# A change to a kernel

A Trainium2 kernel in raw Bass. Each change is traced through the code before it is run; then its result is given, and at the end why.

## The inputs

The reference program's inputs, by name, type and shape:

~~~text
L0_attn_x: float32 [4, 1024, 128]
L0_attn_W_in: float32 [128, 512]
L0_attn_conv_w: float32 [256, 4]
L0_attn_conv_b: float32 [256]
L0_attn_W_xproj: float32 [256, 40]
L0_attn_W_dt: float32 [8, 256]
L0_attn_b_dt: float32 [256]
L0_attn_A_log: float32 [256, 16]
L0_attn_D: float32 [256]
L0_attn_W_out: float32 [256, 128]
L0_ffn_wg: float32 [128, 8]
L0_ffn_w1: float32 [8, 128, 512]
L0_ffn_b1: float32 [8, 512]
L0_ffn_w2: float32 [8, 512, 128]
L0_ffn_b2: float32 [8, 128]
L1_attn_Wq: float32 [128, 128]
L1_attn_Wk: float32 [128, 128]
L1_attn_Wv: float32 [128, 128]
L1_attn_Wo: float32 [128, 128]
L1_attn_Wf1: float32 [128, 8]
L1_attn_Wf2: float32 [8, 128]
L1_attn_Wg1: float32 [128, 8]
L1_attn_Wg2: float32 [8, 128]
L1_attn_norm_weight: float32 [128]
L1_ffn_phi_w: float32 [2048, 128]
L1_ffn_phi_b: float32 [2048]
L1_ffn_expert_w: float32 [64, 128, 128]
L1_ffn_expert_b: float32 [64, 128]
~~~

## The kernel

This version passes the check below. Parts that the changes do not touch are left out, as marked.

~~~python
from contextlib import ExitStack
import numpy as np
import concourse.bass as bass
from concourse import mybir
F32 = mybir.dt.float32
BF16 = mybir.dt.bfloat16
U32 = mybir.dt.uint32
ALU = mybir.AluOpType
ACT = mybir.ActivationFunctionType
AX = mybir.AxisListType.X
P = 128
CHUNK = 512
EPS = 1e-5
LOWEST = -3.0e38
BATCH, TIME, D = 4, 1024, 128
TOKENS = BATCH * TIME
TILES = TOKENS // P
PER_BATCH = TIME // P
HALVES = TIME // CHUNK
CHUNKS = TOKENS // CHUNK
# ... lines 21 to 31 left out
HEADS, HD = 16, 8
NEXP, PSLOT = 64, 32
SOFT = NEXP * PSLOT
ST = SOFT // P
EPT = P // PSLOT
NH = NEXP // 2
UNITS = 2 * TILES
RING = 4
# ... lines 40 to 44 left out
def build(nc, a, out, disp, ytok):
    with ExitStack() as ctx:
# ... lines 47 to 49 left out
        def sem(name):
            if name not in sems:
                sems[name] = ctx.enter_context(nc.semaphore(name))
            return sems[name]
        def ds(start, size):
            return bass.ds(start, size)
        def repeat(eng, n, body):
            body(0, True)
            with eng.Fori(1, n) as i:
                body(i, False)
        X = sb("X", [P, TILES, D])
# ... lines 61 to 132 left out
        cut = Cut()
        cut.at = ARENA - 9 * SOFT // 2 - 2 * D
# ... lines 135 to 142 left out
        cut = Cut()
# ... lines 144 to 161 left out
        cut = Cut()
# ... lines 163 to 171 left out
        cut.at = pre
# ... lines 173 to 176 left out
        cut.at = pre
# ... lines 178 to 180 left out
        NW = 4
        dA = cut([DT, TIME])
        w = cut([NW, TIME])
        dlt = [delta, delta2]
        cut = Cut()
# ... lines 186 to 188 left out
        g_s = cut([BATCH, TIME])
        og = cut([BATCH, TIME])
# ... lines 191 to 193 left out
        kv = cut([NW, TIME])
        nrm = cut([2, CHUNK])
        head_sum = cut([HD, P])
        Wvv = cut([HD, P])
        cut = Cut()
        We = cut([NEXP, D])
        Yt = cut([ST, D])
# ... lines 201 to 204 left out
        eb = cut([ST, D])
# ... lines 206 to 211 left out
        cut.at = NEXP * D
# ... lines 213 to 216 left out
        cut.at = ring_at
# ... lines 218 to 222 left out
        cut.at = combine_at
        Ec = cut([2, ST, CHUNK])
# ... lines 225 to 230 left out
        def pbank(i, n=1):
            return ps[:, i, :] if n == 1 else ps[:, i:i + n, :].rearrange("p a b -> p (a b)")
        def over(t, n):
            return t.unsqueeze(2).to_broadcast([t.shape[0], t.shape[1], n])
        def below(i, n):
            return isinstance(i, int) and i < n
        def dispatch_loop(eng, units):
            units(0)
            units(1)
            with eng.Fori(2, UNITS // RING - 1) as i:
                units(i)
            units(UNITS // RING - 1)
        def stage_end(eng, k):
            eng.drain().then_inc(sem("stage"), 1)
            eng.wait_ge(sem("stage"), ENGINES * (k + 1))
# ... lines 246 to 260 left out
        def _(sp_):
            for b in range(BATCH):
                sp_.dma_start(X[:, PER_BATCH * b:PER_BATCH * (b + 1), :],
                              a["L0_attn_x"][b].rearrange("(j p) d -> p j d", p=P)).then_inc(sem(f"x_in{b}"), 16)
            for dst, src in loads[0]:
                sp_.dma_start(dst, src).then_inc(sem("consts0"), 16)
            def clear(m):
                for t, name in ((disp[m], "disp_zero"), (ytok[m], "ytok_zero")):
                    width = t.shape[1]
                    sp_.dma_start(t.rearrange("(p a) d -> p a d", p=P),
                                  zero[:, 0:width].unsqueeze(1).to_broadcast([P, SLOTS // P, width])).then_inc(sem(name), 16)
            sp_.wait_ge(sem("zeroed"), 1)
            clear(0)
            for dst, src in loads[1]:
                sp_.dma_start(dst, src).then_inc(sem("consts1"), 16)
            stage_end(sp_, 0)
            def experts(m, k):
                dsp = disp[m].rearrange("(e c j p) d -> p (e c) j d", c=EC, j=PER_CHUNK, p=P)
                def weights(e, b):
                    sp_.dma_start(w1s[:, b, :], a["L0_ffn_w1"][ds(e, 1), :, :].rearrange("a d h -> (a d) h"))\
                        .then_inc(sem(f"w_in{b}"), 16)
                    sp_.dma_start(w2s[:, b, :, :], a["L0_ffn_w2"][ds(e, 1), :, :].rearrange("a (k p) d -> p (a k) d", p=P))\
# ... lines 283 to 285 left out
                for g in range(TILES // PUT):
                    sp_.wait_ge(sem(f"put{g}"), 16 * K * PUT * (m + 1))
                def pair(i, first, last=False):
                    for p in range(2):
                        for c in range(EC):
                            if not (first and p == 0):
                                sp_.wait_ge(sem("d_T"), 16 * m + 4 * i + 2 * p + c - 1)
                                sp_.wait_ge(sem("y_at"), 16 * m + 4 * i + 2 * p + c - 1)
                            sp_.dma_start(dtile[:, c, :, :], dsp[:, ds(4 * i + 2 * p + c, 1), :, :].rearrange("p a j d -> p (a j) d"))\
                                .then_inc(sem(f"d_in{c}"), 16)
                        if not (first and p == 0) and not (last and p == 1):
                            sp_.wait_ge(sem("l2"), 16 * m + 4 * i + 2 * p)
                            weights(2 * i + p + 1, 1 - p)
                pair(0, True)
                with sp_.Fori(1, E // 2 - 1) as i:
                    pair(i, False)
                pair(E // 2 - 1, False, True)
                for c in range(EC):
                    sp_.wait_ge(sem(f"y_put{c}"), 16 * PER_CHUNK * E * (m + 1))
                yv = ytok[m].rearrange("(t p q) d -> p t q d", p=P, q=K)
                for g in range(TILES // GROUP):
                    sp_.dma_start(yg[:, GROUP * g:GROUP * (g + 1), :, :], yv[:, GROUP * g:GROUP * (g + 1), :, :])\
                        .then_inc(sem(f"got{g}"), 16)
                stage_end(sp_, k + 1)
            experts(0, 0)
# ... lines 311 to 330 stand in the diff
            pool.memset(mean_w[:, :], 1.0 / P).then_inc(sem("ones"), 1)
            pool.memset(ones64[:, :], 1.0).then_inc(sem("ones"), 1)
            pool.memset(eps[:, :], EPS).then_inc(sem("ones"), 1)
            stage_end(pool, 0)
            def experts(m, k):
# ... lines 336 to 354 left out
                repeat(pool, E, store)
                stage_end(pool, k + 1)
            experts(0, 0)
            def mamba(b, first):
                for n in range(DS):
                    for d in range(DT):
# ... lines 361 to 364 left out
                        if not (first and u < NW):
                            hold(pool, sem("ysum"), 32 * b + u + 1 - NW)
                        pool.tensor_tensor(w[:, u % NW, :], dtu[:, d, :], Bs[:, n % 2, :], ALU.mult)\
                            .then_inc(sem("dBu"), 1)
            repeat(pool, BATCH, mamba)
            stage_end(pool, 2)
            experts(1, 2)
            def soft(s, k):
                base = UNITS * s
                def normalise(u, r):
                    hold(pool, sem("rD"), u + 1)
                    if not below(u, RING):
                        hold(pool, sem("slotX"), u + 1 - RING)
                    pool.tensor_tensor(Dd[:, r, :].rearrange("p (n q) -> p n q", q=PSLOT),
                                       Ed[:, r, :].rearrange("p (n q) -> p n q", q=PSLOT),
                                       over(rD[:, r, :], PSLOT), ALU.mult).then_inc(sem("Dd"), 1)
                def shift(u, r):
                    hold(pool, sem("mD"), u + 1)
                    if not below(u, RING):
                        hold(pool, sem("Dd"), u + 1 - RING)
                    pool.tensor_tensor(Ed[:, r, :].rearrange("p (n q) -> p n q", q=PSLOT),
                                       Lc[:, r, :].rearrange("p (n q) -> p n q", q=PSLOT),
                                       over(mD[:, r, :], PSLOT), ALU.subtract).then_inc(sem("Es"), 1)
                def units(i):
                    for r in range(RING):
                        u = base + RING * i + r
                        shift(u, r)
                        if not below(RING * i + r, 2):
                            normalise(u - 2, (r - 2) % RING)
                dispatch_loop(pool, units)
# ... lines 395 to 401 stand in the diff
                    hold(pool, sem("kv_scan"), HD * b + v + 1)
                    pool.tensor_tensor(kv[:, v % NW, :], q_s[:, ds(b, 1), :].rearrange("p a t -> p (a t)"), kv[:, v % NW, :],
                                       ALU.mult).then_inc(sem("qS"), 1)
            repeat(pool, BATCH, gla)
            stage_end(pool, 6)
            soft(1, 6)
        @block.scalar
        def _(act):
            chain = Chain(act, "act_chain")
            act.preload_act_table_set("natural_log_exp_and_others")
            def ln_scale(n, c):
                hold(act, sem("ln_var"), 8 * n + c + 1)
                act.activation(ln_s[:, 6, ds(4 * c, 4)], ln_s[:, 5, ds(4 * c, 4)], ACT.Ln).then_inc(sem("ln_ln"), 1)
                hold(act, sem("ln_ln"), 8 * n + c + 1)
                act.activation(ln_s[:, 7, ds(4 * c, 4)], ln_s[:, 6, ds(4 * c, 4)], ACT.Exp, scale=-0.5)\
                    .then_inc(sem("ln_rstd"), 1)
            def ln_copies(n, b, h, bank):
                c = 2 * b + h
                if n in KEPT:
                    hold(act, sem("ln_x"), 8 * n + c + 1)
                    act.activation(XN[:, ds(4 * c, 4), 0:D], stage[:, h, :].rearrange("p (j d) -> p j d", d=D),
                                   ACT.Copy).then_inc(sem("ln_keep"), 1)
                hold(act, sem("ln_T"), 8 * n + c + 1)
                act.activation(XT[:, ds(b, 1), CONV_PAD + CHUNK * h:CONV_PAD + CHUNK * (h + 1)].rearrange("p a t -> p (a t)"),
                               pbank(bank), ACT.Copy).then_inc(sem("ln_XT"), 1)
            for c in range(CHUNKS):
                ln_scale(0, c)
                if c:
                    ln_copies(0, (c - 1) // 2, (c - 1) % 2, 0)
            ln_copies(0, BATCH - 1, 1, 0)
            stage_end(act, 0)
            def experts(m, k):
# ... lines 434 to 444 left out
                def chunks(i, first, last=False):
                    for p in range(2):
                        for c in range(EC):
# ... lines 448 to 453 left out
                            if not (last and p == 1 and c == EC - 1):
                                evac_T(v + 1, 1 - c)
                chunks(0, True)
                with act.Fori(1, E // 2 - 1) as i:
# ... lines 458 to 460 left out
                for c in range(CHUNKS):
                    ln_scale(n, c)
                    if c:
                        ln_copies(n, (c - 1) // 2, (c - 1) % 2, 0)
                ln_copies(n, BATCH - 1, 1, 0)
                stage_end(act, k + 1)
            experts(0, 0)
            act.preload_act_table(ACT.Silu)
            def project(b, first):
                for h in range(HALVES):
# ... lines 471 to 477 left out
                    for d in range(DT):
                        hold(act, sem("u_sb"), DT * v + d + 1)
                        if not below(v, 1):
# ... lines 481 to 498 left out
            repeat(act, BATCH, project)
# ... lines 500 to 504 left out
            def softplus(b, first, last=False):
                for h in range(HALVES):
                    v = 2 * b + h
                    more = not (last and h == 1)
# ... lines 509 to 522 left out
            with act.Fori(1, BATCH - 1) as i:
# ... lines 524 to 541 left out
            repeat(act, BATCH, scan_in)
            for c in range(CHUNKS):
                ln_scale(2, c)
                if c:
                    ln_copies(2, (c - 1) // 2, (c - 1) % 2, 6)
            ln_copies(2, BATCH - 1, 1, 6)
            stage_end(act, 2)
            experts(1, 2)
            def soft(s, k):
                base = UNITS * s
                def copy_xt(t, r):
                    if not below(t, 2):
# ... lines 554 to 556 left out
                def copy_xn(t, r):
                    if not below(t, 2):
# ... lines 559 to 561 left out
                def copy_L(u, r):
                    hold(act, sem("L"), base + u + 1)
                    if not below(u, RING):
# ... lines 565 to 567 left out
                def units(i):
                    last = isinstance(i, int) and i == UNITS // RING - 1
                    for r in range(RING):
                        u = RING * i + r
                        if not (last and r == RING - 1):
                            copy_L(u + 1, (r + 1) % RING)
                        if r % 2 == 0:
                            if not last:
                                copy_xt(2 * i + 2 + r // 2, r // 2)
                            if not below(u, 1):
# ... lines 578 to 598 left out
                for h in range(2):
                    hold(act, sem("slot_n"), 2 * s + h + 1)
                    act.activation(slotA[:, 1024 * h:1024 * (h + 1)], slotA[:, 1024 * h:1024 * (h + 1)], ACT.Tanh)\
                        .then_inc(sem("slot_t"), 1)
                stage_end(act, k + 1)
# ... lines 604 to 610 stand in the diff
                            hold(act, sem("yT_ps"), v - 1)
                        act.activation(Ec[:, c, t, :], pbank(t % 4), ACT.Exp, bias=phi_bc[:, t:t + 1])\
                            .then_inc(sem("Ec"), 1)
                def finish(v):
                    hold(act, sem("Z"), v + 1)
                    act.activation(lnz, pbank(4), ACT.Ln).then_inc(sem("lnz"), 1)
                    hold(act, sem("lnz"), v + 1)
                    act.activation(Rz, lnz, ACT.Exp, scale=-1.0).then_inc(sem("Rz"), 1)
                def copy_y(v):
                    hold(act, sem("yT_ps"), v + 1)
                    act.activation(yT, pbank(5), ACT.Copy).then_inc(sem("yT"), 1)
                base = CHUNKS * s
                exp_T(base, 0, True)
                finish(base)
                exp_T(base + 1, 1, True)
                copy_y(base)
                finish(base + 1)
                with act.Fori(1, CHUNKS // 2) as i:
# ... lines 629 to 644 stand in the diff
                for h in range(HALVES):
                    v = 2 * b + h
                    hold(act, sem("low_ps"), v + 1)
                    act.activation(low[0:HD, 0, :], pbank(2)[0:HD, :], ACT.Copy).then_inc(sem("low"), 1)
                    act.activation(low[0:HD, 1, :], pbank(3)[0:HD, :], ACT.Copy).then_inc(sem("low"), 1)
# ... lines 650 to 654 left out
                    for j, t in enumerate((f_s, g_s)):
# ... lines 656 to 658 left out
            repeat(act, BATCH, gla_in)
            act.preload_act_table_set("natural_log_exp_and_others")
            def square(v, b, h, early):
                if not early:
                    hold(act, sem("ms"), v - 1)
                act.activation(sq[:, h, :], og[:, ds(b, 1), CHUNK * h:CHUNK * (h + 1)].rearrange("p a t -> p (a t)"), ACT.Square)\
                    .then_inc(sem("sq"), 1)
# ... lines 666 to 671 stand in the diff
                    if not (first and h == 0):
                        hold(act, sem("nrm"), v)
# ... lines 674 to 690 stand in the diff
        def _(dve):
            chain = Chain(dve, "dve_chain")
            dve.memset(zero[:, :], 0.0).then_inc(sem("zeroed"), 1)
            chain(dve.memset(XT[:, :, 0:CONV_PAD], 0.0))
            def ln_statistics(n, c):
                v = 8 * n + c
                for j in range(PER_CHUNK):
                    ins = dve.bn_stats(stats[:, ds(4 * c + j, 1), :].rearrange("p a b -> p (a b)"),
                                       X[:, ds(4 * c + j, 1), :].rearrange("p a b -> p (a b)"))
# ... lines 700 to 703 left out
                dve.tensor_tensor(two_mean, even(1), odd(1), ALU.add)
                dve.tensor_tensor(gap, even(1), odd(1), ALU.subtract)
                dve.tensor_tensor(m2, even(2), odd(2), ALU.add).then_inc(sem("ln_step"), 1)
                dve.wait_ge(sem("ln_step"), 3 * v + 2)
                dve.scalar_tensor_tensor(gap2, gap, 0.25, gap, ALU.mult, ALU.mult)
                dve.tensor_scalar(mean, two_mean, 0.5, None, ALU.mult)
                dve.tensor_scalar(var0, m2, 1.0 / D, EPS, ALU.mult, ALU.add).then_inc(sem("ln_step"), 1)
                dve.wait_ge(sem("ln_step"), 3 * v + 3)
                dve.tensor_tensor(var, var0, gap2, ALU.add).then_inc(sem("ln_var"), 1)
            def ln_apply(n, c, h):
                v = 8 * n + c
                dve.wait_ge(sem("ln_rstd"), v + 1)
                if not (isinstance(v, int) and v < 2):
                    dve.wait_ge(sem("ln_T"), v - 1)
                    if n in KEPT and not (isinstance(c, int) and c < 2):
                        dve.wait_ge(sem("ln_keep"), 8 * KEPT.index(n) + c - 1)
                for j in range(PER_CHUNK):
                    t = 4 * c + j
                    ins = dve.tensor_scalar(stage[:, h, D * j:D * (j + 1)], X[:, ds(t, 1), :].rearrange("p a d -> p (a d)"),
                                            ln_s[:, 8, ds(t, 1)], ln_s[:, 7, ds(t, 1)], ALU.subtract, ALU.mult)
                ins.then_inc(sem("ln_x"), 1)
            for c in range(CHUNKS):
# ... lines 726 to 728 left out
                if c:
                    ln_apply(0, c - 1, (c - 1) % 2)
            ln_apply(0, CHUNKS - 1, 1)
            dve.wait_ge(sem("consts0"), 16 * len(loads[0]))
            chain(dve.tensor_copy(tri[:, :], tri_f))
            def derive():
# ... lines 735 to 743 left out
                for j in range(3):
                    chain(dve.tensor_copy(part, rest))
                    if j == 0:
                        chain(dve.tensor_scalar(acc, part, ident[0:3, 0:1], None, ALU.mult))
                    else:
                        chain(dve.scalar_tensor_tensor(acc, part, ident[0:3, j:j + 1], acc, ALU.mult, ALU.add))
# ... lines 750 to 753 left out
            stage_end(dve, 0)
            def experts(m, k):
# ... lines 756 to 759 left out
                for q, top in enumerate((m1, m2)):
# ... lines 761 to 763 left out
                    chain(dve.tensor_tensor(g8[1], g8[0], revb, ALU.mult))
# ... lines 765 to 767 left out
                    if q == 0:
                        chain(dve.scalar_tensor_tensor(g8[2], mask[:, 0, :].rearrange("p (t e) -> p t e", e=E), LOWEST, lg,
                                                       ALU.mult, ALU.add))
# ... lines 771 to 773 left out
                chain(dve.tensor_scalar(den, e2, 1.0, None, ALU.add))
                chain(dve.reciprocal(gt1, den))
                chain(dve.tensor_tensor(gt2, e2, gt1, ALU.mult))
# ... lines 777 to 782 left out
                for e in range(E):
                    ins = dve.tensor_tensor_scan(iv[:, :, e], ones64[:, :], tv[:, :, e], 0.0, ALU.mult, ALU.add)
                chain(ins)
                chain(dve.tensor_tensor(tmp, incl, total, ALU.subtract))
                chain(dve.tensor_tensor(loc, tmp, inside, ALU.add))
                chain(dve.tensor_tensor(tmp, loc, mask.rearrange("p a b -> p (a b)"), ALU.mult))
                place, ok, lc, base, slot, far = g64[0:6]
                chain(dve.tensor_reduce(place, tmp.rearrange("p (t e) -> p t e", e=E), AX, ALU.add))
                chain(dve.tensor_scalar(ok, place, CAP + 0.5, None, ALU.is_lt))
                okv = ok.rearrange("p (a b) -> p a b", b=TILES)
                for q, g in enumerate((gt1, gt2)):
                    chain(dve.scalar_tensor_tensor(gate[:, q, :], g, 0.5, okv[:, q, :], ALU.mult, ALU.mult))
                chain(dve.tensor_scalar(lc, place, float(CAP), -1.0, ALU.min, ALU.add))
                chain(dve.tensor_scalar(base, rank.rearrange("p a b -> p (a b)"), -float(CAP), float(SLOTS), ALU.mult, ALU.add))
                chain(dve.tensor_tensor(slot, base, lc, ALU.add))
                chain(dve.tensor_scalar(far, ok, -FAR, FAR, ALU.mult, ALU.add))
                chain(dve.tensor_copy(XN[:, :, D], row_id[:, :]))
                dve.tensor_tensor(put_at, far, slot, ALU.add).then_inc(sem("slots"), 1)
                if m == 0:
                    derive()
                for g in range(TILES // PUT):
                    dve.wait_ge(sem(f"put{g}"), 16 * PUT * (K * m + 1))
                    ids = XN[:, PUT * g:PUT * (g + 1), D]
                    dve.tensor_scalar(ids, ids, 1.0, None, ALU.add).then_inc(sem("second"), 1)
                sbase = 16 * m
                def places(v, c, loaded, used):
                    rows = dtile[:, c, :, D]
                    dve.wait_ge(sem(f"d_in{c}"), 16 * loaded)
                    if not below(v, 1):
                        dve.wait_ge(sem("y_at"), v)
                    if not below(used, 1):
                        dve.wait_ge(sem(f"y_put{c}"), 16 * PER_CHUNK * used)
                    dve.tensor_scalar(empty, rows, 0.5, FAR, ALU.is_lt, ALU.mult).then_inc(sem("empty"), 1)
                    dve.wait_ge(sem("empty"), v + 1)
                    dve.scalar_tensor_tensor(y_at[:, PER_CHUNK * c:PER_CHUNK * (c + 1)], rows, -1.0, empty, ALU.add, ALU.add)\
                        .then_inc(sem("y_at"), 1)
                def chunks(i, first):
                    for p in range(2):
                        for c in range(EC):
                            r = 4 * i + 2 * p + c
                            v = sbase + r
                            for hb in (1, 3):
                                dve.wait_ge(sem("l1"), HB * v + hb + 1)
                                dve.tensor_scalar(hT[:, c, hb, :], pbank(2 + hb),
                                                  b1[:, ds(2 * i + p, 1), hb:hb + 1].rearrange("p a b -> p (a b)"), 0.0,
                                                  ALU.add, ALU.max).then_inc(sem("hT_dve"), 1)
# ... lines 829 to 832 left out
                def add_bias(v, c, e, stored):
                    dve.wait_ge(sem("l2"), v + 1)
                    if not below(stored, 1):
                        dve.wait_ge(sem(f"y_put{c}"), 16 * PER_CHUNK * stored)
                    dve.tensor_tensor(yo[:, c, :, :], pbank(6 + c).rearrange("p (j d) -> p j d", d=D),
                                      b2[:, ds(e, 1), :].to_broadcast([P, PER_CHUNK, D]), ALU.add).then_inc(sem("y_out"), 1)
# ... lines 839 to 866 left out
            def project(b, first):
                for h in range(HALVES):
                    v = 2 * b + h
                    for j in range(1, DCONV):
                        for d in range(DT):
                            dve.wait_ge(sem(f"tap{d}"), 3 * v + j)
                            dve.scalar_tensor_tensor(cacc[:, d, :], tap(d, h, j), conv_w[:, d, j:j + 1], cacc[:, d, :],
                                                     ALU.mult, ALU.add).then_inc(sem(f"conv{d}" if j == DCONV - 1 else f"tap{d}"), 1)
# ... lines 875 to 878 left out
            def deltas(b, first):
                for h in range(HALVES):
                    v = 2 * b + h
                    for d in range(DT):
                        dve.wait_ge(sem("sp1"), DT * v + d + 1)
                        dve.tensor_scalar(sp_relu[:, h, d, :], pbank(DT * h + d), b_dt[:, d:d + 1], 0.0, ALU.add, ALU.max)\
# ... lines 885 to 887 left out
                    for d in range(DT):
                        dve.tensor_tensor(dlt[d][:, ds(b * TIME + CHUNK * h, CHUNK)], sp_relu[:, h, d, :], sp_ln[:, h, d, :],
                                          ALU.add).then_inc(sem("delta"), 1)
            repeat(dve, BATCH, deltas)
# ... lines 892 to 896 left out
            def steps_times_u(b):
                for d in range(DT):
                    ins = dve.tensor_tensor(dtu[:, d, :], dlt[d][:, ds(b * TIME, TIME)],
                                            uc[:, d, ds(b, 1), :].rearrange("p a t -> p (a t)"), ALU.mult)
                ins.then_inc(sem("dtu"), 1)
            def scans(b, first, last=False):
# ... lines 903 to 906 left out
                def scale(u):
# ... lines 908 to 910 left out
                    dve.tensor_tensor(w[:, u % NW, :], w[:, u % NW, :], Cs[:, n % 2, :], ALU.mult).then_inc(sem("hC"), 1)
                for u in range(DT * DS):
# ... lines 913 to 915 left out
                    dve.tensor_tensor_scan(w[:, u % NW, :], dA[:, d, :], w[:, u % NW, :], 0.0, ALU.mult, ALU.add)\
                        .then_inc(sem("scan"), 1)
                    scale(u)
                if not last:
# ... lines 920 to 922 left out
                for d in range(DT):
                    ins = dve.scalar_tensor_tensor(ub(d), ub(d), D_skip[:, d:d + 1], pbank(4 + 2 * d, 2), ALU.mult, ALU.add)
                ins.then_inc(sem("yD"), 1)
                dve.wait_ge(sem("yD"), b + 1)
                for d in range(DT):
                    ins = dve.tensor_tensor(ub(d), ub(d), zb(d), ALU.mult)
# ... lines 929 to 931 left out
            with dve.Fori(1, BATCH - 1) as i:
                scans(i, False)
            scans(BATCH - 1, False, True)
            for c in range(CHUNKS):
                dve.wait_ge(sem("m_out"), c + 1)
                xb = X[:, 4 * c:4 * (c + 1), :]
                chain(dve.tensor_tensor(xb, xb, pbank(c % 4).rearrange("p (j d) -> p j d", d=D), ALU.add))
                dve.nop().then_inc(sem("m_add"), 1)
                ln_statistics(2, c)
                if c:
                    ln_apply(2, c - 1, (c - 1) % 2)
            ln_apply(2, CHUNKS - 1, 1)
            stage_end(dve, 2)
            experts(1, 2)
            def soft(s, k):
                base = UNITS * s
                def maxima(u, t, r):
                    dve.wait_ge(sem("Lc"), u + 1)
                    if not below(u, RING):
# ... lines 951 to 955 left out
                def sums(u, r):
                    dve.wait_ge(sem("Ed"), u + 1)
                    dve.tensor_reduce(sD[:, r, :], Ed[:, r, :].rearrange("p (n q) -> p n q", q=PSLOT), AX, ALU.add)\
# ... lines 959 to 961 left out
                def units(i):
                    for r in range(RING):
                        u = base + RING * i + r
                        maxima(u, 2 * i + r // 2, r)
                        if not below(RING * i + r, 1):
# ... lines 967 to 975 left out
                chain(dve.tensor_scalar(mCs[:, :, 0:PSLOT], mxC[:, 0, :, :], -1.0, None, ALU.mult))
                dve.scalar_tensor_tensor(mCs[:, :, PSLOT:2 * PSLOT], mxC[:, 0, :, :], -1.0, mCs[:, :, 0:PSLOT],
                                         ALU.mult, ALU.subtract).then_inc(sem("mCs"), 1)
# ... lines 979 to 982 left out
                for h in range(2):
                    dve.wait_ge(sem("slot_r"), 2 * s + h + 1)
                    dve.tensor_tensor(slotA[:, 1024 * h:1024 * (h + 1)], slotA[:, 1024 * h:1024 * (h + 1)],
                                      slotB[:, 1024 * h:1024 * (h + 1)], ALU.mult).then_inc(sem("slot_n"), 1)
                for g in range(4):
# ... lines 988 to 990 left out
                    dve.tensor_tensor(Yt[:, 4 * g:4 * (g + 1), :], pbank(4 + g).rearrange("p (s h) -> p s h", h=D),
                                      eb[:, 4 * g:4 * (g + 1), :], ALU.add).then_inc(sem("Yt"), 1)
                stage_end(dve, k + 1)
                base = CHUNKS * s
                def normalise(v, c):
                    dve.wait_ge(sem("Ec"), ST * (v + 1))
                    ec = Ec[:, c, :, :]
                    for j, (dst, lo, hi) in enumerate(((t8, ec[:, 0:8, :], ec[:, 8:16, :]), (t4, t8[:, 0:4, :], t8[:, 4:8, :]),
# ... lines 999 to 1001 left out
                        dve.tensor_tensor(dst, lo, hi, ALU.add).then_inc(sem("tree"), 1)
                    dve.wait_ge(sem("Rz"), v + 1)
                    dve.tensor_tensor(ec, ec, Rz.unsqueeze(1).to_broadcast([P, ST, CHUNK]), ALU.mult).then_inc(sem("C"), 1)
                def residual(v, i2, c):
                    dve.wait_ge(sem("y_tok"), v + 1)
                    xb = X[:, ds(8 * i2 + 4 * c, 4), :]
                    dve.scalar_tensor_tensor(xb, pbank(6).rearrange("p (j d) -> p j d", d=D), 0.5, xb, ALU.mult, ALU.add)\
                        .then_inc(sem("s_add"), 1)
                    if s == 0:
                        dve.wait_ge(sem("s_add"), v + 1)
# ... lines 1012 to 1015 left out
                with dve.Fori(1, CHUNKS // 2) as i:
                    if s == 0:
                        ln_apply(4, 2 * i - 2, 0)
                    normalise(base + 2 * i, 0)
                    residual(base + 2 * i - 1, i - 1, 1)
                    if s == 0:
# ... lines 1022 to 1032 stand in the diff
                                      Wv[:, :].rearrange("p (h v) -> p h v", v=HD)[:, :, v:v + 1].to_broadcast([P, HEADS, HD]))
            ins.then_inc(sem("Wvv"), 1)
            def gla_in(b, first):
                for h in range(HALVES):
                    v = 2 * b + h
                    for j, (t, c) in enumerate(((q_s, float(HD) ** -0.5), (k_s, 1.0))):
                        dve.wait_ge(sem("qk_sig"), 2 * v + j + 1)
                        dve.scalar_tensor_tensor(t[:, ds(b, 1), CHUNK * h:CHUNK * (h + 1)].rearrange("p a t -> p (a t)"),
                                                 pbank(j), c, sg[:, j, :], ALU.mult, ALU.mult).then_inc(sem("qk"), 1)
            with dve.Fori(0, BATCH) as i:
# ... lines 1043 to 1068 stand in the diff
                xb = X[:, ds(4 * v, 4), :]
# ... lines 1070 to 1079 stand in the diff
                    dve.scalar_tensor_tensor(nrm[:, h, :], og[:, ds(b, 1), CHUNK * h:CHUNK * (h + 1)].rearrange("p a t -> p (a t)"),
                                             norm_w[:, 0:1], rms[:, 1, :], ALU.mult, ALU.mult).then_inc(sem("nrm"), 1)
                    if not (first and h == 0):
# ... lines 1083 to 1088 stand in the diff
        def _(pe):
            pe.wait_ge(sem("ones"), 4)
            pe.wait_ge(sem("consts0"), 16 * len(loads[0]))
            def ln_turn(n, c, h, bank):
                v = 8 * n + c
                pe.wait_ge(sem("ln_x"), v + 1)
                if not (isinstance(v, int) and v == 0):
                    pe.wait_ge(sem("ln_XT"), v)
                for j in range(PER_CHUNK):
                    ins = pe.transpose(pbank(bank)[:, P * j:P * (j + 1)], stage[:, h, P * j:P * (j + 1)], ident[:, :])
                ins.then_inc(sem("ln_T"), 1)
# ... lines 1100 to 1107 left out
            for c in range(CHUNKS):
                ln_turn(0, c, c % 2, 0)
# ... lines 1110 to 1112 left out
            stage_end(pe, 0)
            def xt(b, h, shift=0):
                return XT[:, ds(b, 1), CONV_PAD + CHUNK * h - shift:CONV_PAD + CHUNK * (h + 1) - shift].rearrange("p a t -> p (a t)")
            def experts(m, k):
# ... lines 1117 to 1147 left out
                def chunks(i, first, last=False):
                    for p in range(2):
                        for c in range(EC):
# ... lines 1151 to 1154 left out
                            if not (last and p == 1 and c == 1):
# ... lines 1156 to 1159 left out
                with pe.Fori(1, E // 2 - 1) as i:
# ... lines 1161 to 1163 left out
                for c in range(CHUNKS):
                    ln_turn(2 * m + 1, c, c % 2, 0)
                stage_end(pe, k + 1)
            experts(0, 0)
            def project(b, first):
                for h in range(HALVES):
                    v = 2 * b + h
                    for d in range(DT):
                        if not (first and h == 0):
                            pe.wait_ge(sem("u_sb"), DT * (v - 1) + d + 1)
                        pe.matmul(pbank(d), W_in[:, P * d:P * (d + 1)], xt(b, h), start=True, stop=True).then_inc(sem("u_ps"), 1)
                    for d in range(DT):
                        if not (first and h == 0):
                            pe.wait_ge(sem("zs"), DT * (v - 1) + d + 1)
                        pe.matmul(pbank(2 + d), W_in[:, DI + P * d:DI + P * (d + 1)], xt(b, h), start=True, stop=True)\
# ... lines 1179 to 1181 left out
            def low_rank(v, b, h):
                pe.wait_ge(sem("uc"), DT * (v + 1))
                if not below(v, 2):
# ... lines 1185 to 1190 left out
            repeat(pe, BATCH, project)
# ... lines 1192 to 1194 left out
            def steps(b, first):
                for h in range(HALVES):
# ... lines 1197 to 1204 left out
            repeat(pe, BATCH, steps)
            pe.wait_ge(sem("pre_all"), 1)
            def spread(v, b, n, early):
                for q, name in enumerate(("Bs", "Cs")):
                    if not early:
                        pe.wait_ge(sem(name), v)
                    for h in range(HALVES):
# ... lines 1212 to 1214 left out
            def scans(b, first, last=False):
                def add(u):
                    n, d = u // DT, u % DT
                    pe.wait_ge(sem("hC"), 32 * b + u + 1)
                    if u == 0 and not first:
                        pe.wait_ge(sem("yD"), b)
                    for h in range(HALVES):
                        ins = pe.matmul(pbank(4 + 2 * d + h), ident[:, :], w[:, u % NW, CHUNK * h:CHUNK * (h + 1)],
                                        start=(n == 0), stop=(n == DS - 1))
                    ins.then_inc(sem("ysum"), 1)
                for n in range(DS):
# ... lines 1226 to 1228 left out
                    elif not last:
                        spread(v, b + 1, n + 2 - DS, False)
                    for d in range(DT):
                        add(DT * n + d)
# ... lines 1233 to 1235 left out
            with pe.Fori(1, BATCH - 1) as i:
# ... lines 1237 to 1239 left out
            for c in range(CHUNKS):
# ... lines 1241 to 1249 left out
                if c > 1:
                    ln_turn(2, c - 2, c % 2, 6)
                if c > 2:
                    gates(2, c - 3)
            for c in range(CHUNKS - 3, CHUNKS):
                if c > CHUNKS - 3:
                    ln_turn(2, c, c % 2, 6)
                gates(2, c)
            stage_end(pe, 2)
            experts(1, 2)
            def soft(s, k):
                base = UNITS * s
                def logits(u, t, r):
# ... lines 1263 to 1265 left out
                    if not below(u, 2):
# ... lines 1267 to 1281 left out
                def units(i):
                    for r in range(RING):
# ... lines 1284 to 1286 left out
                        if not below(i, 1):
                            gather(u - RING, t - 2, r, below(t - 2, 1), False)
# ... lines 1289 to 1322 left out
                stage_end(pe, k + 1)
                base = CHUNKS * s
                def logits_T(v, b, c, early):
                    for t in range(ST):
                        if not (early and t < 4):
                            pe.wait_ge(sem("Ec"), ST * v + t - 3)
                        pe.matmul(pbank(t % 4), phiT[:, P * t:P * (t + 1)], xt(b, c), start=True, stop=False)
                        pe.matmul(pbank(t % 4), row128[:, :],
                                  mCT[0:64, ds(b * TIME + CHUNK * c, CHUNK)], start=False, stop=True).then_inc(sem("LT"), 1)
# ... lines 1332 to 1334 left out
                def combine(v, c, early):
                    pe.wait_ge(sem("C"), v + 1)
                    if not early:
                        pe.wait_ge(sem("yT"), v)
                    for t in range(ST):
                        ins = pe.matmul(pbank(5), Yt[:, t, :], Ec[:, c, t, :], start=(t == 0), stop=(t == ST - 1))
                    ins.then_inc(sem("yT_ps"), 1)
                def turn_y(v, early):
                    pe.wait_ge(sem("yT"), v + 1)
                    if not early:
                        pe.wait_ge(sem("s_add"), v)
                    for j in range(PER_CHUNK):
                        ins = pe.transpose(pbank(6)[:, P * j:P * (j + 1)], yT[:, P * j:P * (j + 1)], ident[:, :])
# ... lines 1348 to 1355 stand in the diff
                with pe.Fori(1, CHUNKS // 2) as i:
# ... lines 1357 to 1365 stand in the diff
                turn_y(base + CHUNKS - 1, False)
# ... lines 1367 to 1373 stand in the diff
                    v = 2 * b + h
                    if not (first and h == 0):
                        pe.wait_ge(sem("low"), 2 * v)
                    pe.matmul(pbank(2)[0:HD, :], Wf1[:, :], xt(b, h), start=True, stop=True)
                    pe.matmul(pbank(3)[0:HD, :], Wg1[:, :], xt(b, h), start=True, stop=True).then_inc(sem("low_ps"), 1)
                    for j, W in enumerate((Wq, Wk)):
                        if not (first and h == 0):
                            pe.wait_ge(sem("qk"), 2 * (v - 1) + j + 1)
                        pe.matmul(pbank(j), W[:, :], xt(b, h), start=True, stop=True).then_inc(sem("qk_ps"), 1)
                    pe.wait_ge(sem("low"), 2 * (v + 1))
                    for j, W in enumerate((Wf2, Wg2)):
                        if not (first and h == 0):
                            pe.wait_ge(sem("fg"), 2 * (v - 1) + j + 1)
                        pe.matmul(pbank(4 + j), W[:, :], low[0:HD, j, :], start=True, stop=True).then_inc(sem("fg_ps"), 1)
# ... lines 1388 to 1406 stand in the diff
                    for h in range(HALVES):
# ... lines 1408 to 1420 stand in the diff
                    pe.wait_ge(sem("rms0"), v - 1)
                pe.matmul(pbank(h), head_mean[:, :], sq[:, h, :], start=True, stop=True).then_inc(sem("ms"), 1)
# ... lines 1423 to 1428 stand in the diff
                    if not first:
                        pe.wait_ge(sem("a_add"), v - 1)
                    for j in range(PER_CHUNK):
# ... lines 1432 to 1445 stand in the diff
    i = np.arange(P)
    f = np.float32
    hs = np.zeros((P, HD, P), f)
    for v in range(HD):
        for h in range(HEADS):
            hs[h * HD:(h + 1) * HD, v, h * HD + v] = 1.0
    return {
# ... lines 1453 to 1458 left out
        "k_head_mean": (i[:, None] // HD == i[None, :] // HD).astype(f) / HD,
# ... lines 1460 to 1489 left out
~~~

## The check

Each version is built for the chip and then run in the instruction-level simulator with its race detector on. The run must end, and the outputs must be finite and agree with the reference within bounds. A version can fail by a data race, a semaphore race, a deadlock, NaN or inf, wrong values, a read of memory that it has not written, or a refusal by the build. The simulator fills memory that was never written with NaN and refuses most reads of bytes that still belong to an earlier tile.

## Change 1, to the kernel above

~~~diff
--- before.py
+++ after.py
@@ -311,20 +311,24 @@
             clear(1)
             stage_end(sp_, 2)
             experts(1, 2)
-            def soft(k):
+            def soft(k, last=False):
                 sp_.dma_start(We, a["L1_ffn_expert_w"].rearrange("n d h -> d n h")).then_inc(sem("we"), 16)
                 ebs = a["L1_ffn_expert_b"].rearrange("(s j) h -> j s h", j=EPT)
                 for j in range(EPT):
                     sp_.dma_start(eb[PSLOT * j:PSLOT * (j + 1), :, :], ebs[j].partition_broadcast(PSLOT))\
                         .then_inc(sem("we"), 16)
                 stage_end(sp_, k + 1)
-                stage_end(sp_, k + 2)
+                if not last:
+                    stage_end(sp_, k + 2)
             soft(3)
             sp_.dma_start(head_sum, a["k_head_sum"]).then_inc(sem("head_sum"), 16)
             stage_end(sp_, 6)
-            soft(6)
-            sp_.dma_start(out.rearrange("b (j p) d -> p (b j) d", p=P), X[:, :, :]).then_inc(sem("x_out"), 16)
-            sp_.wait_ge(sem("x_out"), 16)
+            soft(6, True)
+            for c in range(CHUNKS):
+                sp_.wait_ge(sem("s_add"), CHUNKS + c + 1)
+                sp_.dma_start(out.rearrange("b (j p) d -> p (b j) d", p=P)[:, 4 * c:4 * (c + 1), :], X[:, 4 * c:4 * (c + 1), :])\
+                    .then_inc(sem("x_out"), 16)
+            sp_.wait_ge(sem("x_out"), 16 * CHUNKS)
         @block.gpsimd
         def _(pool):
             pool.memset(onesb[:, :], 1.0).then_inc(sem("ones"), 1)
@@ -395,7 +399,8 @@
                 for r in (2, 3):
                     normalise(base + UNITS - RING + r, r)
                 stage_end(pool, k + 1)
-                stage_end(pool, k + 2)
+                if s == 0:
+                    stage_end(pool, k + 2)
             soft(0, 3)
             def gla(b, first):
                 for v in range(HD):
@@ -604,7 +609,7 @@
                 act.preload_act_table_set("natural_log_exp_and_others")
                 def exp_T(v, c, first, before=None):
                     for t in range(ST):
-                        if before and t == ST // 2:
+                        if before and t == ST - 4:
                             ln_scale(4, 2 * before[0] + before[1])
                         hold(act, sem("LT"), ST * v + t + 1)
                         if t == 0 and not first:
@@ -629,16 +634,19 @@
                     for c in range(2):
                         v = base + 2 * i + c
                         exp_T(v, c, False, (i - 1, c) if s == 0 else None)
+                        copy_y(v - 1)
                         if s == 0:
                             ln_copies(4, i - 1, c, 7)
-                        copy_y(v - 1)
                         finish(v)
+                if s == 0:
+                    ln_scale(4, CHUNKS - 2)
                 copy_y(base + CHUNKS - 1)
                 if s == 0:
-                    for c in range(2):
-                        ln_scale(4, CHUNKS - 2 + c)
-                        ln_copies(4, BATCH - 1, c, 7)
-                stage_end(act, k + 2)
+                    ln_copies(4, BATCH - 1, 0, 7)
+                    ln_scale(4, CHUNKS - 1)
+                    ln_copies(4, BATCH - 1, 1, 7)
+                if s == 0:
+                    stage_end(act, k + 2)
             soft(0, 3)
             act.preload_act_table(ACT.Sigmoid)
             def gla_in(b, first):
@@ -666,6 +674,8 @@
             def head_norm(b, first, last=False):
                 for h in range(HALVES):
                     v = 2 * b + h
+                    if not below(v, 2):
+                        ln_scale(5, v - 2)
                     hold(act, sem("ms"), v + 1)
                     act.activation(rms[:, 0, :], pbank(h), ACT.Ln, bias=eps[:, :]).then_inc(sem("rms0"), 1)
                     hold(act, sem("rms0"), v + 1)
@@ -674,17 +684,17 @@
                     act.activation(rms[:, 1, :], rms[:, 0, :], ACT.Exp, scale=-0.5).then_inc(sem("rms"), 1)
                     if not (last and h == 1):
                         square(v + 1, b + h, 1 - h, first and h == 0)
-                    if not (first and h == 0):
-                        ln_scale(5, v - 1)
-                        ln_copies(5, b if h else b - 1, 1 - h, 7)
+                    if not below(v, 2):
+                        ln_copies(5, b - 1, h, 7)
             hold(act, sem("og"), BATCH)
             square(0, 0, 0, True)
             head_norm(0, True)
             with act.Fori(1, BATCH - 1) as i:
                 head_norm(i, False)
             head_norm(BATCH - 1, False, True)
-            ln_scale(5, CHUNKS - 1)
-            ln_copies(5, BATCH - 1, 1, 7)
+            for h in range(HALVES):
+                ln_scale(5, CHUNKS - 2 + h)
+                ln_copies(5, BATCH - 1, h, 7)
             stage_end(act, 6)
             soft(1, 6)
         @block.vector
@@ -1022,11 +1032,13 @@
                         ln_apply(4, 2 * i - 1, 1)
                     normalise(base + 2 * i + 1, 1)
                     residual(base + 2 * i, i, 0)
+                if s == 0:
+                    ln_apply(4, CHUNKS - 2, 0)
                 residual(base + CHUNKS - 1, CHUNKS // 2 - 1, 1)
                 if s == 0:
-                    ln_apply(4, CHUNKS - 2, 0)
                     ln_apply(4, CHUNKS - 1, 1)
-                stage_end(dve, k + 2)
+                if s == 0:
+                    stage_end(dve, k + 2)
             soft(0, 3)
             for v in range(HD):
                 ins = dve.tensor_copy(Wvv[:, v, :].rearrange("p (h k) -> p h k", k=HD),
@@ -1043,26 +1055,26 @@
                 gla_in(i, False)
             dve.wait_ge(sem("fg"), 2 * CHUNKS)
             dve.wait_ge(sem("qk"), 2 * CHUNKS)
+            def gated(b):
+                dve.wait_ge(sem("osum"), HD * (b + 1))
+                dve.tensor_tensor(og[:, ds(b, 1), :].rearrange("p a t -> p (a t)"), g_s[:, ds(b, 1), :].rearrange("p a t -> p (a t)"),
+                                  pbank(4, 2), ALU.mult).then_inc(sem("og"), 1)
             def gla(b, first):
                 kb = k_s[:, ds(b, 1), :].rearrange("p a t -> p (a t)")
                 fb = f_s[:, ds(b, 1), :].rearrange("p a t -> p (a t)")
-                def outer(v):
+                for v in range(HD):
                     n = HD * b + v
                     dve.wait_ge(sem("vb"), n + 1)
-                    if not (first and v < NW):
+                    if not below(n, NW):
                         dve.wait_ge(sem("osum"), n + 1 - NW)
                     dve.tensor_tensor(kv[:, v % NW, :], kb, pbank(2 * (v % 2), 2), ALU.mult).then_inc(sem("kv"), 1)
-                outer(0)
-                for v in range(HD):
-                    if v + 1 < HD:
-                        outer(v + 1)
-                    dve.wait_ge(sem("kv"), HD * b + v + 1)
+                    dve.wait_ge(sem("kv"), n + 1)
                     dve.tensor_tensor_scan(kv[:, v % NW, :], fb, kv[:, v % NW, :], 0.0, ALU.mult, ALU.add)\
                         .then_inc(sem("kv_scan"), 1)
-                dve.wait_ge(sem("osum"), HD * (b + 1))
-                dve.tensor_tensor(og[:, ds(b, 1), :].rearrange("p a t -> p (a t)"), g_s[:, ds(b, 1), :].rearrange("p a t -> p (a t)"),
-                                  pbank(4, 2), ALU.mult).then_inc(sem("og"), 1)
+                    if v == 1 and not first:
+                        gated(b - 1)
             repeat(dve, BATCH, gla)
+            gated(BATCH - 1)
             dve.wait_ge(sem("og"), BATCH)
             def attended(v, h):
                 dve.wait_ge(sem("a_out"), v + 1)
@@ -1070,10 +1082,11 @@
                 dve.tensor_tensor(xb, xb, pbank(2 + h).rearrange("p (j d) -> p j d", d=D), ALU.add).then_inc(sem("a_add"), 1)
                 dve.wait_ge(sem("a_add"), v + 1)
                 ln_statistics(5, v)
-                ln_apply(5, v, h)
             def head_norm(b, first):
                 for h in range(HALVES):
                     v = 2 * b + h
+                    if not below(v, 2):
+                        ln_apply(5, v - 2, h)
                     dve.wait_ge(sem("rms"), v + 1)
                     if not (first and v < 2):
                         dve.wait_ge(sem("a_out"), v - 1)
@@ -1083,6 +1096,8 @@
                         attended(v - 1, 1 - h)
             repeat(dve, BATCH, head_norm)
             attended(CHUNKS - 1, 1)
+            ln_apply(5, CHUNKS - 2, 0)
+            ln_apply(5, CHUNKS - 1, 1)
             stage_end(dve, 6)
             soft(1, 6)
         @block.tensor
@@ -1348,8 +1363,8 @@
                     ins.then_inc(sem("y_tok"), 1)
                 e0 = s == 0
                 logits_T(base, 0, 0, True)
+                logits_T(base + 1, 0, 1, False)
                 total(base)
-                logits_T(base + 1, 0, 1, False)
                 combine(base, 0, e0)
                 total(base + 1)
                 turn_y(base, e0)
@@ -1357,9 +1372,9 @@
                     for c in range(2):
                         v = base + 2 * i + c
                         logits_T(v, i, c, False)
+                        combine(v - 1, 1 - c, False)
                         if s == 0:
                             ln_turn(4, 2 * (i - 1) + c, c, 7)
-                        combine(v - 1, 1 - c, False)
                         total(v)
                         turn_y(v - 1, False)
                 combine(base + CHUNKS - 1, 1, False)
@@ -1367,7 +1382,8 @@
                 if s == 0:
                     for c in range(2):
                         ln_turn(4, CHUNKS - 2 + c, c, 7)
-                stage_end(pe, k + 2)
+                if s == 0:
+                    stage_end(pe, k + 2)
             soft(0, 3)
             def gla_in(b, first):
                 for h in range(HALVES):
@@ -1388,19 +1404,18 @@
             repeat(pe, BATCH, gla_in)
             pe.wait_ge(sem("fg"), 2 * CHUNKS)
             pe.wait_ge(sem("qk"), 2 * CHUNKS)
-            def gla(b, first):
-                def values(v):
-                    n = HD * b + v
-                    if not (first and v < 2):
-                        pe.wait_ge(sem("kv"), n - 1)
-                    if v == 0 and first:
-                        pe.wait_ge(sem("Wvv"), 1)
-                    for h in range(HALVES):
-                        ins = pe.matmul(pbank(2 * (v % 2) + h), Wvv[:, v, :], xt(b, h), start=True, stop=True)
-                    ins.then_inc(sem("vb"), 1)
-                def add(v):
-                    if v == 0 and first:
-                        pe.wait_ge(sem("head_sum"), 16)
+            def values(n, b, v):
+                if not below(n, 2):
+                    pe.wait_ge(sem("kv"), n - 1)
+                for h in range(HALVES):
+                    ins = pe.matmul(pbank(2 * (v % 2) + h), Wvv[:, v, :], xt(b, h), start=True, stop=True)
+                ins.then_inc(sem("vb"), 1)
+            def gla(b, first, last=False):
+                for v in range(HD):
+                    if v + 2 < HD:
+                        values(HD * b + v + 2, b, v + 2)
+                    elif not last:
+                        values(HD * b + v + 2, b + 1, v + 2 - HD)
                     pe.wait_ge(sem("qS"), HD * b + v + 1)
                     if v == 0 and not first:
                         pe.wait_ge(sem("og"), b)
@@ -1408,13 +1423,14 @@
                         ins = pe.matmul(pbank(4 + h), head_sum[:, v, :], kv[:, v % NW, CHUNK * h:CHUNK * (h + 1)],
                                         start=(v == 0), stop=(v == HD - 1))
                     ins.then_inc(sem("osum"), 1)
-                values(0)
-                values(1)
-                for v in range(HD):
-                    if v + 2 < HD:
-                        values(v + 2)
-                    add(v)
-            repeat(pe, BATCH, gla)
+            pe.wait_ge(sem("Wvv"), 1)
+            pe.wait_ge(sem("head_sum"), 16)
+            values(0, 0, 0)
+            values(1, 0, 1)
+            gla(0, True)
+            with pe.Fori(1, BATCH - 1) as i:
+                gla(i, False)
+            gla(BATCH - 1, False, True)
             def mean_square(v, h, early):
                 pe.wait_ge(sem("sq"), v + 1)
                 if not early:
@@ -1423,6 +1439,8 @@
             def head_norm(b, first, last=False):
                 for h in range(HALVES):
                     v = 2 * b + h
+                    if not below(v, 2):
+                        ln_turn(5, v - 2, h, 7)
                     if not (last and h == 1):
                         mean_square(v + 1, 1 - h, first and h == 0)
                     pe.wait_ge(sem("nrm"), v + 1)
@@ -1432,14 +1450,13 @@
                         ins = pe.matmul(pbank(2 + h)[:, P * j:P * (j + 1)], nrm[:, h, P * j:P * (j + 1)], Wo[:, :],
                                         start=True, stop=True)
                     ins.then_inc(sem("a_out"), 1)
-                    if not (first and h == 0):
-                        ln_turn(5, v - 1, 1 - h, 7)
             mean_square(0, 0, True)
             head_norm(0, True)
             with pe.Fori(1, BATCH - 1) as i:
                 head_norm(i, False)
             head_norm(BATCH - 1, False, True)
-            ln_turn(5, CHUNKS - 1, 1, 7)
+            for h in range(HALVES):
+                ln_turn(5, CHUNKS - 2 + h, h, 7)
             stage_end(pe, 6)
             soft(1, 6)
 def constants():
~~~

### Trace

1. The hunks in order.
- SP `soft`: `last` drops the final `stage_end`; the store becomes eight DMAs, each behind `s_add`, on `x_out`.
- Pool: the second `stage_end` runs only for s == 0.
- ACT `exp_T`: `ln_scale` moves from t = 8 to t = 12 (ST = 16).
- ACT combine: `copy_y(v-1)` precedes `ln_copies`, and the tail is reordered.
- ACT `head_norm`: LN 5 lags two chunks instead of one.
- DVE soft tail: `ln_apply(4, CHUNKS-2, 0)` precedes the last `residual`.
- DVE `gla`: `outer` is no longer one ahead; `gated(b-1)` runs after v == 1 of the next batch.
- DVE `head_norm`: `ln_apply(5, v-2, h)` at the top, plus a tail.
- PE soft: `logits_T(base+1)` precedes `total(base)`; `combine` precedes `ln_turn`.
- PE `gla`: `values` runs two ahead across batches; PE `head_norm`: `ln_turn(5, v-2)` at the top.

2. Store. Does `s_add` >= CHUNKS + c + 1 mean chunk c is final? `residual(v, ...)` increments `s_add` once for v = 0..15, in order on DVE. For s = 1, base = 8, so chunk c corresponds to v = 8 + c and count 9 + c = CHUNKS + c + 1. The increment sits on the instruction writing `X[:, 4c:4c+4]`. Later DVE work touches other chunks, as LN runs only under s == 0. The DMAs share `x_out`, but the only wait is for 128, the full total, so a partial count cannot satisfy it. This is sound.

3. Dropped stages. `soft(1, 6)` used stages 7 and 8. All five engines now omit 8: SP by `last`, Pool, ACT, DVE and PE by `s == 0`. Stage 7 stays on all five. The counts agree.

4. PE soft opening. `logits_T(base+1, 0, 1, False)` waits at t for `Ec` >= 16v + t - 3, up to 16(base+1) + 12. ACT runs `exp_T(base,0)` (16 increments), then `finish(base)`, which needs `Z` from `total(base)`, and only then `exp_T(base+1)`. With the new PE order, `total(base)` comes after `logits_T(base+1)`.
At base = 0, v = 1: t = 0 waits `Ec` >= 13, t = 3 waits 16, t = 4 waits 17. `Ec` = 17 is produced by ACT's first exp of `exp_T(base+1)`, which sits behind `finish(base)`.

5. Is `finish(base)` really before it and does it really need `total`? The printed ACT lines are `exp_T(base, 0, True)`, `finish(base)`, `exp_T(base + 1, 1, True)`. `finish` has `hold(act, sem("Z"), v + 1)` followed by the Ln of `pbank(4)`. The ACT hunks alter nothing there. `total`'s body is left out (lines 1332 to 1334), but `Z` has to come from it: the names printed for the other PE functions carry `LT`, `yT_ps`, `y_tok`, and `pbank(4)` is written by none of them. DVE's `normalise` waits `Rz` for v, which is produced from Z, and `combine` waits `C`. So `Z` cannot come from a later printed step without the same blockage.
Could `hold` be something weaker than a wait? Its definition is left out; on ACT it guards cross-engine reads such as `sem("LT")`, so it acts as a wait.

6. Could the steady loop show whether this order is normal? There PE does `logits_T(v)`, `combine(v-1)`, `total(v)`, `turn_y(v-1)`, and ACT does `exp_T(v)`, `copy_y(v-1)`, `finish(v)`. `total(v-1)` precedes `logits_T(v)` in program order, so `finish(v-1)` is already served. In the new opening `total(base)` follows `logits_T(base+1)`, which differs from the loop.
Hand run: PE issues LT 17 to 20 for v = 1 after `Ec` reaches 13 to 16. At t = 4 it waits for `Ec` >= 16·1 + 4 - 3 = 17. ACT has completed 16 exps and waits for `Z` >= 1. PE's `total(0)` is queued behind the wait on `Ec` >= 17. The PE queue is in order for its waits, since the Trainium skill's page on TensorE lets only LDWEIGHTS be pulled ahead of in-flight matmuls while matmuls stay in program order.

7. Is there another source of `Ec`? Only `exp_T` prints `.then_inc(sem("Ec"), 1)`. DVE's `normalise(0)` waits `Ec` >= 16, then builds its tree and waits `Rz` >= 1, which follows `Z`; it raises neither `Ec` nor `Z`. The omitted line 1332-1334 body of `total` may wait on `tree`, but it cannot run from its place behind `logits_T`. `early` is False in this call, so t < 4 does not skip the waits, and t = 4 would wait under either value. The circle is PE(`Ec` 17) → ACT(`Z` 1) → PE(`total(0)`).

8. Remaining places. In the combine loop at i = 1, c = 0 (v = 2): ACT's `ln_scale(4, 0)` at t = 12 needs DVE's `ln_var`, whose statistics follow `residual(0)`, served by `turn_y(0)` in the opening. DVE then does `ln_apply(4, 0, 0)`, which needs that `ln_rstd`. This raises no second cycle.
The new tail: ACT `ln_scale(4, 6)`, `copy_y(7)`; DVE `ln_apply(4, 6, 0)` before `residual(7)`. Statistics for chunk 6 come with `residual(6)` in the last loop trip, so this is met.

9. `gla` across batches. `values(n)` waits `kv` >= n - 1, so bank pair 2·(v % 2) has been read by n - 2. At v = 6 of batch 0, n = 8 uses batch 1 and index 0: even parity holds, since HD = 8. DVE at b = 1 does v = 0, 1, then `gated(0)` after `osum` >= 8. PE's `values(10)` waits `kv` >= 9, already met by v = 0, and `add` at v = 0 waits `og` >= 1, supplied by `gated(0)`, which needs only batch 0's osums. DVE's n = 8 and 9 wait `osum` >= 5 and 6. This closes without a cycle.

10. `head_norm` at v = 2: DVE `ln_apply(5, 0, 0)` needs `ln_rstd` 41; ACT `ln_scale(5, 0)` needs `ln_var` 41 from `attended(0)`, run in DVE's v = 1 trip, and PE's `ln_turn(5, 0)` follows `ln_x`. PE's `mean_square(2)` was already requested at v = 1, before this turn. ACT's `ms` wait for v = 2 is therefore unobstructed.

11. Weighing. The store, the stage counts, `gla` and the LN lags hold on the printed lines. The reordered opening of PE `soft` closes a circle on every schedule, in `soft(0, 3)`: PE waits for `Ec` 17, ACT for `Z` 1, and `total(base)` stands behind the PE wait. The only unseen support is that `total` raises `Z`. The forecast is a hang.

Verdict before the run: it deadlocks (chance of passing: 3 in 100).

### Result

The version deadlocked.

~~~text
DeadlockException: Deadlock detected!
simulate(): machine quiescent with 64 timeline(s) still parked — deadlock:
  core 0 I-11432: parked on SemWait { wait: SyncWait { sync_type: semaphore, id: 202, ant_name: Some("Ec"), wait_mode: sem_ge_imm, wait_value: Some(17), wait_reg: None }, receive_overhead_ns: 29 }
  core 0 I-1403: parked on SemWait { wait: SyncWait { sync_type: semaphore, id: 109, ant_name: Some("stage"), wait_mode: sem_ge_imm, wait_value: Some(30), wait_reg: None }, receive_overhead_ns: 8 }
  core 0 I-3304: parked on SemWait { wait: SyncWait { sync_type: semaphore, id: 203, ant_name: Some("Z"), wait_mode: sem_ge_imm, wait_value: Some(1), wait_reg: None }, receive_overhead_ns: 8 }
[cut]
~~~

## Trying a fix

Steps 4 to 7 found this circle. `Ec` 17 is PE's wait in `logits_T(base + 1, 0, 1, False)`, `Z` 1 is ACT's in `finish(base)`, and `stage` 30 is the barrier k = 5 behind them; the message is cut there. `total(base)` must go first.

~~~diff
--- before.py
+++ after.py
@@ -1364,6 +1364,6 @@
                 e0 = s == 0
                 logits_T(base, 0, 0, True)
+                total(base)
                 logits_T(base + 1, 0, 1, False)
-                total(base)
                 combine(base, 0, e0)
                 total(base + 1)
~~~

With `total(base)` first, ACT's `Z` wait can end, `exp_T(base + 1)` supplies `Ec` 17 and PE goes on. No count or buffer changes. The risk lies in parts the hang kept from running: the soft loop's tail, `gla` across batches, the two-chunk lag in `head_norm` and the store. Their printed waits close without a circle and guard each reused bank, so only left-out lines such as the body of `total` leave doubt. Chance of passing: 91 in 100.

The patched version passed the check.

The pass confirms that this order ends the hang in the simulator; the patched version was not run on a chip. It cures the fault and gives up one part of the change, the second `logits_T` ahead of the first `total`. The try's "must go first" is too strong: the order of ACT's opening calls is another place to mend. That `total` raises `Z` is inferred, since its body is left out. The other hunks passed together, and no run tested one alone.

## Why change 1 failed

The rule comes from the code: two engines that each run in program order must not each wait for something queued behind the other's wait. Before the change, `total(base)` stood ahead of the second `logits_T`, so the same order of `finish(base)` and `exp_T(base + 1, 1, True)` was safe. A chip would hang likewise, as the Trainium skill's page on hangs lists unsatisfiable waits as a cause; not run.

The trace in hindsight. Steps 4 and 5 decided it, and the hand run in step 6 gives the two values that the message prints. Step 11 overstates its ground: it calls `total` raising `Z` the only unseen support, while step 5 also rested on `hold`, whose definition is left out. The `Z` entry in the message confirms that `hold` really waits. The pass of the patched version, in which the other hunks stand unchanged, finds no fault in the places cleared in steps 2, 3, 8, 9 and 10. Step 8 leaned on unprinted lines for the statistics after `residual(0)`; the pass supports it in the simulator.

To carry over. When a change moves one engine's call ahead of another, take, for each semaphore that the moved call waits for, the largest value and check whether the engine raising it must first wait, directly or through other engines, for something now queued behind that call.
